# A change to a kernel

A Trainium2 kernel in raw Bass. Each change is traced through the code before it is run; then its result is given, and at the end why.

## The inputs

The reference program's inputs, by name, type and shape:

~~~text
L0_attn_x: float32 [16, 512, 128]
L0_attn_ln_g: float32 [128]
L0_attn_ln_b: float32 [128]
L0_attn_Wq: float32 [128, 128]
L0_attn_bq: float32 [128]
L0_attn_Wk: float32 [128, 128]
L0_attn_bk: float32 [128]
L0_attn_Wv: float32 [128, 128]
L0_attn_bv: float32 [128]
L0_attn_Wp: float32 [128, 128]
L0_attn_Wo: float32 [128, 128]
L0_attn_bo: float32 [128]
L0_attn_u_bias: float32 [16, 8]
L0_attn_v_bias: float32 [16, 8]
L0_ffn_k0: bool [256, 512]
L0_ffn_k1: bool [512, 512]
L0_ffn_k2: bool [512, 128]
L0_ffn_s0: float32 []
L0_ffn_s1: float32 []
L0_ffn_s2: float32 []
~~~

## The kernel

This version passes the check below. Parts that the changes do not touch are left out, as marked.

~~~python
from contextlib import ExitStack
import concourse.bass as bass
from concourse import mybir
ALU = mybir.AluOpType
ACT = mybir.ActivationFunctionType
F32 = mybir.dt.float32
F32R = mybir.dt.float32r
U8 = mybir.dt.uint8
P = 128
EPS = 1e-5
GROUP = 4
ROWS = 26
def attention_mlp(nc, x, consts, stack_w, wp, pe_t, k0, k1, k2, out):
    B, S, D = x.shape
    H, DH = 16, 8
    assert D == P and H * DH == P and S == 512 and k0.shape[1] == S
    NT = S // P
    UNITS = B * H
    GROUPS = H // GROUP
    F1, F2 = k0.shape[1], k1.shape[1]
    C1, C2 = F1 // P, F2 // P
    SCALE = float(DH) ** -0.5
    PITCH = S + 1
    SHIFT_H = 8
    CONTENT_LAG = 6
    TURN_H = 2 * CONTENT_LAG + 5
    VALUES_H = TURN_H + 1
    N_X = 4
    N_POS = 4
    N_SC = 6
    N_SHIFT = 6
    N_PT = 4
    N_ACT = 3
    shift = nc.dram_tensor("shift", [N_SHIFT, S * PITCH], F32, kind="Internal").ap()
    with ExitStack() as ctx:
        def sb(name, shape, dt=F32):
            return ctx.enter_context(nc.sbuf_tensor(name, shape, dt))
        def psum(name, shape):
            return ctx.enter_context(nc.psum_tensor(name, shape, F32))
        def sem(name):
            return ctx.enter_context(nc.semaphore(name))
        c_sb = sb("c_sb", [P, consts.shape[1]])
        at = [0]
        def const(width):
            at[0] += width
            return c_sb[:, at[0] - width:at[0]]
        id_sb = const(P)
        cols = const(8)
        G, BB, BO, S0, S1, S2, LOW_Q, LOW_K = (cols[:, i:i + 1] for i in range(8))
        bv_row = const(D)
        w_sb = {n: const(D) for n in ("v", "o")}
        bias_q = const(GROUPS)
        bk_rows = const(GROUPS * DH).rearrange("p (g d) -> p g d", d=DH)
        uk_rows = const(GROUPS * DH).rearrange("p (g d) -> p g d", d=DH)
        u_all = const(D).rearrange("p (h d) -> p h d", d=DH)
        v_all = const(D).rearrange("p (h d) -> p h d", d=DH)
        assert at[0] == consts.shape[1]
        stack_w_sb = sb("stack_w_sb", [P, 2, GROUPS * P])
        wq, wk = stack_w_sb[:, 0, :], stack_w_sb[:, 1, :]
        bias_k = sb("bias_k", [P, GROUPS])
        biased = sb("biased", [P, H, DH])
        by_bias = sb("by_bias", [P, 2, H])
        bk_uk = sb("bk_uk", [P, GROUPS, DH])
        col2 = sb("col2", [P, 2])
        w0 = sb("w0", [P, F1], F32R)
        w1 = sb("w1", [P, C1, F2], F32R)
        w2 = sb("w2", [P, C2, D], F32R)
# ... lines 68 to 76 left out
        z_t = sb("z_t", [P, S])
        z_q = sb("z_q", [P, S])
        QS = sb("q_stack", [P, GROUPS, S], F32R)
        KS = sb("k_stack", [P, GROUPS, S], F32R)
        PS = sb("p_stack", [P, GROUPS, S], F32R)
        v_sb = sb("v_sb", [P, 2, NT, H, DH + 1])
        pos_sb = sb("pos_sb", [P, N_POS, NT, PITCH])
        sc_sb = sb("sc_sb", [P, N_SC, NT, S])
# ... lines 85 to 90 left out
        wp_sb, pe_sb = o_t, heads[:, :, :, :].rearrange("p t h d -> p (t h d)")
# ... lines 92 to 100 left out
        ps_con = psum("ps_con", [P, 2, S])
        ps_pt = psum("ps_pt", [P, 2, S])
        ps_av = psum("ps_av", [P, 4, P])
        ps_job = psum("ps_job", [P, S])
        s_c = sem("s_c")
        s_w = sem("s_w")
        s_wb = sem("s_wb")
        s_ones = sem("s_ones")
        s_bias = sem("s_bias")
        s_wf = sem("s_wf")
        s_x = [sem(f"s_x{i}") for i in range(N_X)]
        s_chain = sem("s_chain")
        s_pool = sem("s_pool")
        s_bn = sem("s_bn")
        s_st = sem("s_st")
        s_rstd = sem("s_rstd")
        s_zt = sem("s_zt")
        s_x1, s_z = sem("s_x1n"), sem("s_z")
        s_job = sem("s_job")
        s_jev = sem("s_jev")
        s_hl = sem("s_hl")
        s_qs, s_ks, s_ps = sem("s_qs"), sem("s_ks"), sem("s_ps")
        s_pos, s_con = sem("s_pos"), sem("s_con")
# ... lines 124 to 126 left out
        s_ttr = sem("s_ttr")
        s_sub = sem("s_sub")
        s_pt = sem("s_pt")
        s_exp = sem("s_exp")
        s_av = sem("s_av")
        s_oev = sem("s_oev")
        s_out = sem("s_out")
        ONES = 4
        def wait(eng, s, n):
            if n > 0:
                eng.wait_ge(s, n)
        ORDER = []
        AT = {}
        def add(half, name, b, c=0, many=1):
            AT.setdefault(half, []).append((name, b, c, 0, many))
            for i in range(1, many):
                AT.setdefault(half + i, []).append((name, b, c, i, many))
        EARLY = ((-32, "TZ", 0), (-31, "PG", 0), (-30, "QG", 0), (0, "KG", 0), (1, "PG", 1), (1, "T1", 0),
                 (2, "QG", 1), (4, "PG", 2), (4, "L0", 0), (5, "L0", 1), (6, "KG", 1), (7, "PG", 3), (7, "L0", 2),
                 (8, "V", 0), (9, "QG", 2), (10, "KG", 2), (11, "L0", 3))
        FRONT = ((-16, "T1", 0), (-9, "TZ", 0), (-6, "V", 0), (-5, "QG", 0), (-3, "L0", 0), (-1, "KG", 0),
                 (1, "KG", 1), (2, "QG", 1), (3, "L0", 1), (7, "L0", 2), (9, "QG", 2), (10, "KG", 2), (11, "L0", 3))
        MIDDLE = ((12, "L1", 0, 2), (14, "KG", 3), (15, "QG", 3), (17, "L1", 1, 2), (20, "L1", 2, 2),
                  (24, "L1", 3, 2), (36, "L2", 0, 2), (38, "TO", 0), (40, "TO", 1))
        BACK = ((51, "TO", 2), (54, "TO", 3), (60, "TH", 0), (62, "WO", 0), (64, "TY", 0))
        END = ((46, "TO", 2), (51, "TO", 3), (52, "TH", 0), (53, "WO", 0), (54, "TY", 0))
        for b in range(B):
            for half, name, c, *many in (FRONT if b else EARLY) + MIDDLE + (BACK if b < B - 1 else END):
                add(32 * b + half, name, b, c, *many)
        STATS, NORM_X, NORM_Z = -50, -41, -27
        HALVES = range(-32, 2 * UNITS + 32)
        STEPS = range(-16, UNITS + 16)
        for h in HALVES:
            ORDER += [j[:3] for j in AT.get(h, []) if j[3] == j[4] - 1]
        JOB = {j: i + 1 for i, j in enumerate(ORDER)}
        def parts(h):
            return AT.get(h, [])
        def taken(h):
            return [j[:3] for j in AT.get(h, []) if j[3] == j[4] - 1]
        def job(name, b, c=0):
            return JOB[(name, b, c)] if b >= 0 else 0
        BANK = {("TZ", 0, 0): ps_pt[:, 0, :], ("QG", 0, 0): ps_pt[:, 1, :], ("PG", 0, 0): ps_con[:, 0, :],
                ("PG", 0, 1): ps_con[:, 1, :], ("PG", 0, 2): ps_con[:, 0, :], ("PG", 0, 3): ps_con[:, 1, :],
                ("KG", 0, 0): ps_pt[:, 0, :]}
        RAW = {("QG", 0, 0): sc_sb[:, 4, 0, :], ("KG", 0, 0): sc_sb[:, 4, 1, :], ("PG", 0, 0): sc_sb[:, 5, 0, :],
               ("PG", 0, 1): sc_sb[:, 5, 1, :], ("PG", 0, 2): sc_sb[:, 5, 2, :], ("PG", 0, 3): sc_sb[:, 5, 3, :]}
        SPLITS = ("T1", "L0", "L1", "QG", "KG")
        ACTS = {}
        for j in ORDER:
            if j[0] in SPLITS and j not in RAW:
                ACTS[j] = len(ACTS)
        def batch_at(h, half):
            b, rest = divmod(h - half, 32)
            return b if rest == 0 and 2 <= b < B else None
        def unit(n, lag):
            return n - lag if 0 <= n - lag < UNITS else None
        def half_of(h, lag):
            k = h - lag
            return divmod(k, 2) if 0 <= k < 2 * UNITS else (None, None)
        def blocks(h, lag):
            u, i = divmod(h - lag, 2)
            return [(v, t) for v, t in ((u - 1, i + 2), (u, i)) if 0 <= v < UNITS]
        def content_end(u):
            return 2 * u + 3 + 2 * CONTENT_LAG
        def score_halves(h):
            return min(max(h + 1, 0), 2 * UNITS + 2)
        def scored(h, lag):
            k = h - lag
            return 0 if k < 0 else min(k + 1, 2) + 2 * max(min(k, 2 * UNITS - 1) - 1, 0) \
                + min(max(k - 2 * UNITS + 1, 0), 2)
        def scale_rows(eng, b, k):
            src, dst = x_sb[:, b % N_X], (x1_sb, z_sb)[k]
            for t in range(NT):
                last = eng.tensor_scalar(dst[:, t, :], src[:, t, :], mv[:, t, 0:1], rstd[:, k, t:t + 1],
                                         ALU.subtract, ALU.mult)
            last.then_inc((s_x1, s_z)[k], 1)
        def chunks(flat):
            return flat.rearrange("(a q c) -> q a c", a=4, q=P // 4)
        block = ctx.enter_context(nc.Block())
        @block.sync
        def _(sp):
            def load_x(b):
                wait(sp, s_out, 16 * (b - N_X + 1))
                sp.dma_start(x_sb[:, b % N_X].rearrange("p t d -> p (t d)"), chunks(x[b].rearrange("s d -> (s d)"))) \
                  .then_inc(s_x[b % N_X], 16)
            load_x(0)
            sp.dma_start(stack_w_sb[:, :, :].rearrange("p a c -> p (a c)"), stack_w).then_inc(s_w, 16)
            for dst, src in ((k0_u8, k0), (k1_u8, k1), (k2_u8, k2)):
                sp.dma_start(dst, src.rearrange("(a p) n -> p a n", p=P)).then_inc(s_wb, 16)
            load_x(1)
            for n in STEPS:
                it, slot = n // 16, n % 16
                if it >= 2 and slot == 1:
                    sp.wait_ge(s_jev, job("TY", it - 2))
                    sp.dma_start(chunks(out[it - 2].rearrange("s d -> (s d)")),
                                 x_sb[:, (it - 2) % N_X].rearrange("p t d -> p (t d)")).then_inc(s_out, 16)
                if 0 <= it and it + 2 < B and slot == 4:
                    load_x(it + 2)
                u = unit(n, 1)
                if u is not None:
                    sp.wait_ge(s_pe, score_halves(2 * u + 3))
                    if u >= N_SHIFT:
                        v = u - N_SHIFT
                        sp.wait_ge(s_in[v % N_SC], 16 * (v // N_SC + 1))
                    sp.dma_start(chunks(shift[u % N_SHIFT]),
                                 pos_sb[:, u % N_POS].rearrange("p t c -> p (t c)")) \
                      .then_inc(s_out_w[u % N_POS], 16)
            sp.wait_ge(s_jev, job("TY", B - 1))
            sp.dma_start(chunks(out[B - 1].rearrange("s d -> (s d)")),
                         x_sb[:, (B - 1) % N_X].rearrange("p t d -> p (t d)")).then_inc(s_out, 16)
            sp.wait_ge(s_out, 16 * B)
        @block.gpsimd
        def _(pool):
            done = [0]
            def own(ins):
                done[0] += 1
                ins.then_inc(s_pool, 1)
                pool.wait_ge(s_pool, done[0])
            pool.memset(half_pow[:, :], -0.5).then_inc(s_ones, 1)
            pool.memset(pos_sb[:, :, :, 0:1], 0.0).then_inc(s_ones, 1)
            pool.memset(v_sb[:, :, :, :, DH:DH + 1], 1.0).then_inc(s_ones, 1)
            def scales(b):
                pool.wait_ge(s_st, b + 1)
                own(pool.tensor_scalar(var_eps[:, 1, :], mv[:, :, 1], 1.0 + EPS, EPS * EPS, ALU.mult, ALU.add))
                own(pool.tensor_tensor(rstd[:, 1, :], var_eps[:, 1, :], half_pow[:, :], ALU.pow))
                if b < 2:
                    pool.sem_inc(s_rstd, 1)
                own(pool.tensor_scalar(var_eps[:, 0, :], mv[:, :, 1], EPS, None, ALU.add))
                own(pool.tensor_tensor(rstd[:, 0, :], var_eps[:, 0, :], half_pow[:, :], ALU.pow))
                if b < 2:
                    pool.sem_inc(s_rstd, 1)
            def norm(b, k):
                wait(pool, s_job, job(("T1", "TZ")[k], b - 1))
                scale_rows(pool, b, k)
            def stack(dst, src, low, ready):
                own(pool.tensor_tensor(dst, src, low.broadcast_to([P, S]), ALU.mult))
                own(pool.tensor_tensor(dst, src, dst.bitcast(F32), ALU.subtract))
                pool.sem_inc(ready, 1)
            def split(name, b, c):
                k = ACTS[(name, b, c)]
                src = act_sb[:, k % N_ACT, :]
                pool.wait_ge(s_jev, job(name, b, c))
                if name in ("QG", "KG"):
                    dst, low, ready = {"QG": (QS, LOW_Q, s_qs), "KG": (KS, LOW_K, s_ks)}[name]
                    dst = dst[:, c, :]
                    if b == 0 and c == 1 and name == "QG":
                        pool.wait_ge(s_qs, 1)
                    if b > 0:
                        pool.wait_ge(s_con, scored(content_end(H * (b - 1) + GROUP * (c + 1) - 1), 2 * CONTENT_LAG))
                    own(pool.tensor_tensor(dst, src, low.broadcast_to([P, S]), ALU.mult))
                    pool.tensor_tensor(dst, src, dst.bitcast(F32), ALU.subtract).then_inc(s_hl, 1)
                    pool.wait_ge(s_hl, k + 1)
                    pool.sem_inc(ready, 1)
                else:
                    dst, read = {"T1": (x1_t[:, :, :], job("L0", b - 1, C1 - 1)),
                                 "L0": (h1[:, c], job("L1", b - 1, C2 - 1)),
                                 "L1": (h2[:, c], job("L2", b - 1))}[name]
                    wait(pool, s_job, read)
                    own(pool.tensor_copy(dst[:, 0, :], src))
                    pool.tensor_tensor(dst[:, 1, :], src, dst[:, 0, :].bitcast(F32), ALU.subtract) \
                        .then_inc(s_hl, 1)
            scales(0)
            pool.wait_ge(s_c, 16)
            for h in HALVES:
                for name, b, c in taken(h):
                    if (name, b, c) == ("KG", 0, 0):
                        pool.wait_ge(s_jev, job("KG", 0))
                        stack(KS[:, 0, :], RAW[("KG", 0, 0)], LOW_K, s_ks)
                    elif (name, b, c) in ACTS:
                        split(name, b, c)
                if h == 5:
                    scales(1)
                b = batch_at(h, NORM_X)
                if b is not None:
                    scales(b)
                    norm(b, 0)
# ... lines 303 to 306 left out
        def _(act):
            act.wait_ge(s_ones, ONES)
            act.activation(nmax[:, 0, :], half_pow[:, 0:NT], ACT.Identity, bias=0.0, scale=1.0)
            act.dma_start(c_sb[:, :], consts).then_inc(s_c, 16)
            act.dma_start(wp_sb[:, :], wp).then_inc(s_w, 16)
            act.dma_start(pe_sb[:, :], pe_t).then_inc(s_w, 16)
            act.wait_ge(s_c, 16)
            def take_job(name, b, c):
                k = job(name, b, c)
                if name in ("V", "TO", "WO", "TY"):
                    return
                act.wait_ge(s_job, k)
                if (name, b, c) == ("TZ", 0, 0):
                    act.activation(z_q[:, :], BANK[(name, b, c)], ACT.Identity, bias=BB, scale=G).then_inc(s_jev, 1)
                    return
                if (name, b, c) in RAW:
                    if name == "PG":
                        act.copy(RAW[(name, b, c)], BANK[(name, b, c)]).then_inc(s_jev, 1)
                        return
                    if name == "KG":
                        act.wait_ge(s_bias, 3)
                    bias = (bias_q, bias_k)[name == "KG"]
                    act.activation(RAW[(name, b, c)], BANK[(name, b, c)], ACT.Identity, bias=bias[:, c:c + 1],
                                   scale=1.0).then_inc(s_jev, 1)
                    if name == "QG":
                        act.activation(z_t[:, :].rearrange("d (a q t) -> d t q a", a=4, t=NT),
                                       BANK[("TZ", 0, 0)].rearrange("d (t q a) -> d t q a", a=4, t=NT),
                                       ACT.Identity, bias=BB, scale=G).then_inc(s_zt, 1)
                    return
                if name in SPLITS:
                    wait(act, s_hl, ACTS[(name, b, c)] - N_ACT + 1)
                    dst = act_sb[:, ACTS[(name, b, c)] % N_ACT, :]
                if name == "T1":
                    last = act.copy(dst, ps_job[:, :])
                elif name == "TH":
                    last = act.copy(o_t[:, :], ps_job[:, :])
                elif name == "TZ":
                    last = act.activation(z_q[:, :], ps_job[:, :], ACT.Identity, bias=BB, scale=G)
                elif name in ("QG", "KG"):
                    bias = (bias_q, bias_k)[name == "KG"]
                    last = act.activation(dst, ps_job[:, :], ACT.Identity, bias=bias[:, c:c + 1], scale=1.0)
                elif name in ("L0", "L1"):
                    if b == 0:
                        act.wait_ge(s_bias, 4)
                    k = ("L0", "L1").index(name)
                    last = act.activation(dst, ps_job[:, :], ACT.Relu, scale=col2[:, k:k + 1])
                else:
                    wait(act, s_job, job("TY", b - 1))
                    last = act.activation(y_t[:, :], ps_job[:, :], ACT.Identity, bias=BO, scale=S2)
                last.then_inc(s_jev, 1)
            for h in HALVES:
                u, i = half_of(h, SHIFT_H)
# ... lines 359 to 365 left out
                if todo:
# ... lines 367 to 371 left out
                    if len(to) == 2:
                        to = bass.AP(tensor=to[0].tensor, offset=to[0].offset,
                                     ap=[to[0].ap[0], [to[1].offset - to[0].offset, 2], [1, S]])
                        act.copy(to, ps_pos[:, :, :]).then_inc(s_pe, 1)
                    else:
                        act.copy(to[0], ps_pos[:, 0, :]).then_inc(s_pe, 1)
                u, i = half_of(h, TURN_H)
                if u is not None:
# ... lines 380 to 387 left out
                    take_job(*j)
                for name, b, c in taken(h - 1):
                    if name == "TZ" and b > 0:
                        act.wait_ge(s_jev, job("TZ", b))
                        act.copy(z_t[:, :].rearrange("d (a q t) -> d t q a", a=4, t=NT),
                                 z_q[:, :].rearrange("d (t q a) -> d t q a", a=4, t=NT)).then_inc(s_zt, 1)
        @block.vector
        def _(dve):
            done = [0]
            def own(ins):
                done[0] += 1
                ins.then_inc(s_chain, 1)
                dve.wait_ge(s_chain, done[0])
            dve.memset(ps_av[:, :, :], 0.0).then_inc(s_ones, 1)
            def norm_stats(b, part):
                src = x_sb[:, b % N_X]
                if part == 0:
                    dve.wait_ge(s_x[b % N_X], 16 * (b // N_X + 1))
                    wait(dve, s_x1, b)
                    wait(dve, s_z, b)
                for t in range(2 * part, 2 * part + 2) if part < 2 else ():
                    dve.bn_stats(stats[:, t, :], src[:, t, :]).then_inc(s_bn, 1)
                if part == 2:
                    dve.wait_ge(s_bn, NT * (b + 1))
                    for t in range(NT):
                        last = dve.bn_aggr(mv[:, t, :], stats[:, t, :])
                    last.then_inc(s_st, 1)
            def stack(dst, src, low, ready):
                own(dve.tensor_tensor(dst, src, low.broadcast_to([P, S]), ALU.mult))
                dve.tensor_tensor(dst, src, dst.bitcast(F32), ALU.subtract).then_inc(ready, 1)
            def take_job(name, b, c):
                if name not in ("V", "TO", "WO", "TY"):
                    return
                dve.wait_ge(s_job, job(name, b, c))
                if name == "V":
                    wait(dve, s_av, 2 * H * (b - 1))
                    last = dve.tensor_tensor(
                        v_sb[:, b % 2, :, :, 0:DH],
                        ps_job[:, :].rearrange("p (j h d) -> p j h d", j=NT, d=DH),
                        bv_row.rearrange("p (h d) -> p h d", d=DH).unsqueeze(1)
                        .broadcast_to([P, NT, H, DH]), ALU.add)
                elif name == "TO":
                    four = ps_job[:, :].rearrange("p (h t r) -> p h t r", h=GROUP, t=NT)
                    own(dve.reciprocal(r_sum[:, :, :], four[:, :, :, DH]))
                    last = dve.tensor_tensor(heads[:, :, GROUP * c:GROUP * (c + 1), :].rearrange("p t h d -> p h t d"),
                                             four[:, :, :, 0:DH],
                                             r_sum[:, :, :].unsqueeze(3).broadcast_to([P, GROUP, NT, DH]), ALU.mult)
                elif name == "WO":
                    last = dve.tensor_tensor(y_t[:, :], ps_job[:, :], y_t[:, :], ALU.add)
                else:
                    x_out = x_sb[:, b % N_X].rearrange("p t c -> p (t c)")
                    last = dve.tensor_tensor(x_out, ps_job[:, :], x_out, ALU.add)
                last.then_inc(s_jev, 1)
            for k in range(3):
                norm_stats(0, k)
            dve.wait_ge(s_rstd, 1)
            scale_rows(dve, 0, 1)
            dve.wait_ge(s_c, 16)
            dve.wait_ge(s_w, 48)
            def heads_first(w):
                return w.rearrange("p (h r) -> p h r", r=32)
            for i, (w, by) in enumerate(((wp_sb[:, :], v_all), (wk, u_all))):
                own(dve.tensor_tensor(biased[:, :, :], heads_first(w)[:, :, 0:DH], by, ALU.mult))
                own(dve.reduce_sum(by_bias[:, i, :], biased[:, :, :], axis=mybir.AxisListType.X))
                for r in (ROWS - 2, ROWS - 1):
                    last = dve.tensor_copy(heads_first(w)[:, :, r], by_bias[:, i, :])
                last.then_inc(s_bias, 1)
            own(dve.tensor_tensor(bk_uk[:, :, :], bk_rows, uk_rows, ALU.mult))
            dve.reduce_sum(bias_k[:, :], bk_uk[:, :, :], axis=mybir.AxisListType.X).then_inc(s_bias, 1)
            dve.tensor_scalar(col2[:, 0:2], cols[:, 3:5], 2.0, None, ALU.mult).then_inc(s_bias, 1)
            dve.wait_ge(s_wb, 48)
            half0 = y_t[:, :]
            dve.tensor_scalar(w0[:, :], k0_u8[:, 0, :], 2.0, None, ALU.mult)
            own(dve.tensor_scalar(half0, k0_u8[:, 1, :], 2.0, None, ALU.mult))
            dve.tensor_tensor(w0[:, :], w0[:, :].bitcast(F32), half0, ALU.subtract).then_inc(s_wf, 1)
            dve.wait_ge(s_jev, job("PG", 0, 0))
            stack(PS[:, 0, :], RAW[("PG", 0, 0)], LOW_K, s_ps)
            dve.wait_ge(s_jev, job("QG", 0, 0))
            stack(QS[:, 0, :], RAW[("QG", 0, 0)], LOW_Q, s_qs)
            dve.wait_ge(s_rstd, 2)
            scale_rows(dve, 0, 0)
            for h in HALVES:
                for name, b, c in taken(h):
                    if name == "PG" and c > 0:
                        dve.wait_ge(s_jev, job("PG", 0, c))
                        stack(PS[:, c, :], RAW[("PG", 0, c)], LOW_K, s_ps)
                if 2 <= h < 5:
                    norm_stats(1, h - 2)
                if h == 5:
                    dve.tensor_scalar(w1[:, :, :], k1_u8, 2.0, -1.0, ALU.mult, ALU.add).then_inc(s_wf, 1)
                    dve.tensor_scalar(w2[:, :, :], k2_u8, 2.0, -1.0, ALU.mult, ALU.add).then_inc(s_wf, 1)
                if h == 9:
                    dve.wait_ge(s_rstd, 4)
                    dve.wait_ge(s_job, job("T1", 0))
                    scale_rows(dve, 1, 0)
                    scale_rows(dve, 1, 1)
                o, i = half_of(h - 1, VALUES_H)
                if i == 1 and o % 4 == 3:
                    dve.wait_ge(s_av, 2 * (o + 1))
                    k = o // GROUP
                    if k >= 2:
                        dve.wait_ge(s_job, job("TO", (k - 2) // GROUPS, (k - 2) % GROUPS))
                    dve.tensor_copy(o_sb[:, k % 2, :, :], ps_av[:, :, :]).then_inc(s_oev, 1)
                todo = blocks(h, 2 * CONTENT_LAG)
                before = scored(h - 1, 2 * CONTENT_LAG)
# ... lines 493 to 502 left out
                for k, (m, t) in enumerate(todo):
                    dve.wait_ge(s_ttr, before + k + 1)
                    dve.tensor_scalar(sc_sb[:, m % N_SC, t, :], sc_sb[:, m % N_SC, t, :],
                                      nmax[:, m % N_SC, t:t + 1], None, ALU.subtract).then_inc(s_sub, 1)
                    if k == 0:
                        for j in taken(h):
                            take_job(*j)
                for k in range(3):
                    b = batch_at(h, STATS + k)
                    if b is not None:
                        norm_stats(b, k)
        @block.tensor
        def _(pe):
            pe.wait_ge(s_c, 16)
            pe.wait_ge(s_ones, ONES)
            def job_parts(name, b, c):
                out = BANK.get((name, b, c), ps_job[:, :])
                if name == "QG":
                    return [lambda: pe.matmul(out, wq[:, c * P:(c + 1) * P], z_q[:, :],
                                              start=True, stop=True)]
                if name in ("KG", "V"):
                    pe.wait_ge(s_zt, b + 1)
                if name == "KG":
                    return [lambda: pe.matmul(out, wk[:, c * P:(c + 1) * P], z_t[:, :],
                                              start=True, stop=True)]
                if name == "PG":
                    return [lambda: pe.matmul(out, wp_sb[:, c * P:(c + 1) * P], pe_sb[:, :],
                                              start=True, stop=True)]
                if name == "WO":
                    return [lambda: pe.matmul(ps_job[:, :], w_sb["o"], o_t[:, :], start=True, stop=True)]
                if name in ("T1", "TZ", "V", "TO", "TH", "TY"):
                    def block(t):
                        dst, cut = out[:, t * P:(t + 1) * P], slice(t * P, (t + 1) * P)
                        if name == "V":
                            return pe.matmul(dst, z_t[:, cut], w_sb["v"], start=True, stop=True)
                        if name == "TO":
                            if t == 0:
                                pe.wait_ge(s_oev, GROUPS * b + c + 1)
                            return pe.transpose(dst, o_sb[:, (GROUPS * b + c) % 2, t, :], id_sb)
                        if name == "TH":
                            return pe.transpose(dst, heads[:, t, :, :].rearrange("p h d -> p (h d)"), id_sb)
                        if name == "TY":
                            return pe.transpose(dst, y_t[:, cut], id_sb)
                        src, ready = ((x1_sb, s_x1), (z_sb, s_z))[name == "TZ"]
                        if t == 0:
                            pe.wait_ge(ready, b + 1)
                        return pe.transpose(dst, src[:, t, :], id_sb)
                    return [lambda t=t: block(t) for t in range(NT)]
                w, src, before = {"L0": (w0, x1_t[:, :, :].unsqueeze(1), [("T1", b, 0)]),
                                  "L1": (w1, h1, [("L0", b, a) for a in range(C1)]),
                                  "L2": (w2, h2, [("L1", b, a) for a in range(C2)])}[name]
                def product(a, hl):
                    if b == 0 and c == 0 and a == 0 and hl == 0:
                        pe.wait_ge(s_wf, {"L0": 1, "L1": 2, "L2": 3}[name])
                    if hl == 0:
                        pe.wait_ge(s_hl, ACTS[before[a]] + 1)
                    lhs = w[:, c * P:(c + 1) * P] if name == "L0" else w[:, a, c * P:(c + 1) * P]
                    return pe.matmul(ps_job[:, :], lhs, src[:, a, hl, :],
                                     start=(a == 0 and hl == 0), stop=(a == len(before) - 1 and hl == 1))
                return [lambda a=a, hl=hl: product(a, hl) for a in range(len(before)) for hl in range(2)]
            banked = [0]
            def do_job(name, b, c, part, many):
                k, todo = job(name, b, c), job_parts(name, b, c)
                first, end = (-(-len(todo) * i // many) for i in (part, part + 1))
                if part == 0 and (name, b, c) not in BANK:
                    wait(pe, s_jev, banked[0])
                    banked[0] = k
                if part == 0 and (name, b, c) in BANK:
                    if name in ("QG", "PG") and c == 0:
                        pe.wait_ge(s_w, 48)
                    if name == "PG":
                        pe.wait_ge(s_bias, 1)
                        if c >= 2:
                            pe.wait_ge(s_jev, job("PG", 0, c - 2))
                    if name == "QG":
                        pe.wait_ge(s_jev, job("TZ", 0))
                    if name == "KG":
                        pe.wait_ge(s_bias, 2)
                        pe.wait_ge(s_jev, job("TZ", 0))
                for i in range(first, end):
                    last = todo[i]()
                if end == len(todo):
                    last.then_inc(s_job, 1)
            def at(u):
                h = u % H
                base = 32 * (h % GROUP)
                return slice(base, base + ROWS), h // GROUP
            def positions(u, t, bank, last):
                b, (rows, g) = u // H, at(u)
                if t == 0 and u % GROUP == 0:
                    pe.wait_ge(s_qs, GROUPS * b + g + 1)
                    pe.wait_ge(s_ps, g + 1 if b == 0 else GROUPS)
                ins = pe.matmul(ps_pos[:, bank, :], QS[rows, g, t * P:(t + 1) * P], PS[rows, g, :],
                                start=True, stop=True)
                if last:
                    ins.then_inc(s_pos, 1)
            def content(u, t, bank, before):
                b, (rows, g) = u // H, at(u)
                if t == 0 and u % GROUP == 0:
                    pe.wait_ge(s_ks, GROUPS * b + g + 1)
                wait(pe, s_ttr, before)
                pe.matmul(ps_con[:, bank, :], QS[rows, g, t * P:(t + 1) * P], KS[rows, g, :],
                          start=True, stop=True).then_inc(s_con, 1)
            def turn(u, i):
                if i == 0:
                    pe.wait_ge(s_sub, scored(content_end(u) - 1, 2 * CONTENT_LAG) + 1)
                wait(pe, s_exp, 2 * u + i)
                for j in (2 * i, 2 * i + 1):
                    for t in range(NT):
                        last = pe.transpose(ps_pt[:, j % 2, t * P:(t + 1) * P],
                                            sc_sb[:, u % N_SC, t, j * P:(j + 1) * P], id_sb)
                last.then_inc(s_pt, 1)
            def values(u, i):
                b, h = u // H, u % H
                if i == 0:
                    if h == 0:
                        pe.wait_ge(s_jev, job("V", b))
                    if h % 4 == 0:
                        wait(pe, s_oev, u // 4)
                pe.wait_ge(s_exp, 2 * u + i + 1)
                for j in (2 * i, 2 * i + 1):
                    for t in range(NT):
                        last = pe.matmul(ps_av[32 * t:32 * t + DH + 1, h % 4, :], v_sb[:, b % 2, j, h, :],
                                         pt_sb[:, j, t * P:(t + 1) * P], start=(j == 0), stop=(j == NT - 1))
                last.then_inc(s_av, 1)
            for half in HALVES:
                pos, con = blocks(half, 0), blocks(half, 2 * CONTENT_LAG)
                bank = {v: k for k, v in enumerate(sorted(pos, key=lambda v: v[0] % N_POS))}
                if pos:
                    wait(pe, s_pe, score_halves(half - 1))
                for k in range(2):
                    if k < len(pos):
# ... lines 635 to 638 left out
                u, i = half_of(half, TURN_H)
                if u is not None:
                    turn(u, i)
                for j in parts(half):
                    do_job(*j)
                u, i = half_of(half, VALUES_H)
                if u is not None:
                    values(u, i)
def kernel(**inputs):
# ... lines 648 to 650 left out
    D, S, H, DH = 128, 512, 16, 8
    GR = H // GROUP
    def spread(a):
        a = np.asarray(a)
        lead = a.shape[:-1]
        o = np.zeros((*lead, H, 32), a.dtype)
        for piece in range(3):
            o[..., DH * piece:DH * piece + DH] = a.reshape(*lead, H, DH)
        return o.reshape(*lead, H * 32)
# ... lines 660 to 664 left out
    def every(a):
        return np.broadcast_to(np.asarray(a).reshape(1, -1), (D, np.asarray(a).size))
# ... lines 667 to 671 left out
    bias_q = np.where(ones_rows.reshape(-1) > 0, np.float32(1.0), spread(g["attn_bq"].reshape(1, D))[0])
# ... lines 673 to 681 left out
    def by_row(a):
        return np.ascontiguousarray(np.moveaxis(a.reshape(GR, D, -1), 0, 1)).reshape(D, -1)
# ... lines 684 to 697 left out
    for name, a in data.items():
        a = np.ascontiguousarray(a)
        arrays[f"in_{name}"] = a
        args.append(nc.dram_tensor(f"in_{name}", a.shape, mybir.dt.from_np(a.dtype), kind="ExternalInput").ap())
    out = nc.dram_tensor("out", g["attn_x"].shape, F32, kind="ExternalOutput").ap()
# ... lines 703 to 706 left out
~~~

## The check

Each version is built for the chip and then run in the instruction-level simulator with its race detector on. The run must end, and the outputs must be finite and agree with the reference within bounds. A version can fail by a data race, a semaphore race, a deadlock, NaN or inf, wrong values, a read of memory that it has not written, or a refusal by the build. The simulator fills memory that was never written with NaN and refuses most reads of bytes that still belong to an earlier tile.

## Change 1, to the kernel above

~~~diff
--- before.py
+++ after.py
@@ -61,6 +61,7 @@
         biased = sb("biased", [P, H, DH])
         by_bias = sb("by_bias", [P, 2, H])
         bk_uk = sb("bk_uk", [P, GROUPS, DH])
+        low_bias_q = sb("low_bias_q", [P, 1])
         col2 = sb("col2", [P, 2])
         w0 = sb("w0", [P, F1], F32R)
         w1 = sb("w1", [P, C1, F2], F32R)
@@ -103,10 +104,12 @@
         ps_av = psum("ps_av", [P, 4, P])
         ps_job = psum("ps_job", [P, S])
         s_c = sem("s_c")
-        s_w = sem("s_w")
+        s_wq, s_wk = sem("s_wq"), sem("s_wk")
+        s_wp = sem("s_wp")
         s_wb = sem("s_wb")
         s_ones = sem("s_ones")
         s_bias = sem("s_bias")
+        s_low = sem("s_low")
         s_wf = sem("s_wf")
         s_x = [sem(f"s_x{i}") for i in range(N_X)]
         s_chain = sem("s_chain")
@@ -131,7 +134,7 @@
         s_av = sem("s_av")
         s_oev = sem("s_oev")
         s_out = sem("s_out")
-        ONES = 4
+        ONES = 5
         def wait(eng, s, n):
             if n > 0:
                 eng.wait_ge(s, n)
@@ -141,13 +144,14 @@
             AT.setdefault(half, []).append((name, b, c, 0, many))
             for i in range(1, many):
                 AT.setdefault(half + i, []).append((name, b, c, i, many))
-        EARLY = ((-32, "TZ", 0), (-31, "PG", 0), (-30, "QG", 0), (0, "KG", 0), (1, "PG", 1), (1, "T1", 0),
-                 (2, "QG", 1), (4, "PG", 2), (4, "L0", 0), (5, "L0", 1), (6, "KG", 1), (7, "PG", 3), (7, "L0", 2),
-                 (8, "V", 0), (9, "QG", 2), (10, "KG", 2), (11, "L0", 3))
+        EARLY = ((-32, "TZ", 0), (-31, "QG", 0), (-30, "PG", 0), (0, "KG", 0), (1, "T1", 0), (1, "PG", 1),
+                 (2, "QG", 1), (3, "L0", 0), (4, "L0", 1), (4, "PG", 2), (5, "V", 0), (6, "L0", 2), (7, "KG", 1),
+                 (7, "PG", 3), (8, "L0", 3), (9, "QG", 2), (11, "KG", 2))
         FRONT = ((-16, "T1", 0), (-9, "TZ", 0), (-6, "V", 0), (-5, "QG", 0), (-3, "L0", 0), (-1, "KG", 0),
                  (1, "KG", 1), (2, "QG", 1), (3, "L0", 1), (7, "L0", 2), (9, "QG", 2), (10, "KG", 2), (11, "L0", 3))
         MIDDLE = ((12, "L1", 0, 2), (14, "KG", 3), (15, "QG", 3), (17, "L1", 1, 2), (20, "L1", 2, 2),
                   (24, "L1", 3, 2), (36, "L2", 0, 2), (38, "TO", 0), (40, "TO", 1))
+        WARM = {h: 2 for h in range(12)}
         BACK = ((51, "TO", 2), (54, "TO", 3), (60, "TH", 0), (62, "WO", 0), (64, "TY", 0))
         END = ((46, "TO", 2), (51, "TO", 3), (52, "TH", 0), (53, "WO", 0), (54, "TY", 0))
         for b in range(B):
@@ -167,13 +171,17 @@
             return JOB[(name, b, c)] if b >= 0 else 0
         BANK = {("TZ", 0, 0): ps_pt[:, 0, :], ("QG", 0, 0): ps_pt[:, 1, :], ("PG", 0, 0): ps_con[:, 0, :],
                 ("PG", 0, 1): ps_con[:, 1, :], ("PG", 0, 2): ps_con[:, 0, :], ("PG", 0, 3): ps_con[:, 1, :],
-                ("KG", 0, 0): ps_pt[:, 0, :]}
-        RAW = {("QG", 0, 0): sc_sb[:, 4, 0, :], ("KG", 0, 0): sc_sb[:, 4, 1, :], ("PG", 0, 0): sc_sb[:, 5, 0, :],
-               ("PG", 0, 1): sc_sb[:, 5, 1, :], ("PG", 0, 2): sc_sb[:, 5, 2, :], ("PG", 0, 3): sc_sb[:, 5, 3, :]}
+                ("KG", 0, 0): ps_pt[:, 0, :], ("QG", 0, 1): ps_pt[:, 1, :]}
+        EV = {}
+        for j in ORDER:
+            if j not in BANK or j[0] == "TZ":
+                EV[j] = len(EV) + 1
+        def ev(name, b, c=0):
+            return EV[(name, b, c)] if b >= 0 else 0
         SPLITS = ("T1", "L0", "L1", "QG", "KG")
         ACTS = {}
         for j in ORDER:
-            if j[0] in SPLITS and j not in RAW:
+            if j[0] in SPLITS and j not in BANK:
                 ACTS[j] = len(ACTS)
         def batch_at(h, half):
             b, rest = divmod(h - half, 32)
@@ -210,14 +218,16 @@
                 sp.dma_start(x_sb[:, b % N_X].rearrange("p t d -> p (t d)"), chunks(x[b].rearrange("s d -> (s d)"))) \
                   .then_inc(s_x[b % N_X], 16)
             load_x(0)
-            sp.dma_start(stack_w_sb[:, :, :].rearrange("p a c -> p (a c)"), stack_w).then_inc(s_w, 16)
+            sp.dma_start(wp_sb[:, :], wp).then_inc(s_wp, 16)
+            sp.dma_start(wq, stack_w[:, 0:GROUPS * P]).then_inc(s_wq, 16)
+            sp.dma_start(wk, stack_w[:, GROUPS * P:2 * GROUPS * P]).then_inc(s_wk, 16)
             for dst, src in ((k0_u8, k0), (k1_u8, k1), (k2_u8, k2)):
                 sp.dma_start(dst, src.rearrange("(a p) n -> p a n", p=P)).then_inc(s_wb, 16)
             load_x(1)
             for n in STEPS:
                 it, slot = n // 16, n % 16
                 if it >= 2 and slot == 1:
-                    sp.wait_ge(s_jev, job("TY", it - 2))
+                    sp.wait_ge(s_jev, ev("TY", it - 2))
                     sp.dma_start(chunks(out[it - 2].rearrange("s d -> (s d)")),
                                  x_sb[:, (it - 2) % N_X].rearrange("p t d -> p (t d)")).then_inc(s_out, 16)
                 if 0 <= it and it + 2 < B and slot == 4:
@@ -231,7 +241,7 @@
                     sp.dma_start(chunks(shift[u % N_SHIFT]),
                                  pos_sb[:, u % N_POS].rearrange("p t c -> p (t c)")) \
                       .then_inc(s_out_w[u % N_POS], 16)
-            sp.wait_ge(s_jev, job("TY", B - 1))
+            sp.wait_ge(s_jev, ev("TY", B - 1))
             sp.dma_start(chunks(out[B - 1].rearrange("s d -> (s d)")),
                          x_sb[:, (B - 1) % N_X].rearrange("p t d -> p (t d)")).then_inc(s_out, 16)
             sp.wait_ge(s_out, 16 * B)
@@ -258,19 +268,15 @@
             def norm(b, k):
                 wait(pool, s_job, job(("T1", "TZ")[k], b - 1))
                 scale_rows(pool, b, k)
-            def stack(dst, src, low, ready):
-                own(pool.tensor_tensor(dst, src, low.broadcast_to([P, S]), ALU.mult))
-                own(pool.tensor_tensor(dst, src, dst.bitcast(F32), ALU.subtract))
-                pool.sem_inc(ready, 1)
             def split(name, b, c):
                 k = ACTS[(name, b, c)]
                 src = act_sb[:, k % N_ACT, :]
-                pool.wait_ge(s_jev, job(name, b, c))
+                pool.wait_ge(s_jev, ev(name, b, c))
                 if name in ("QG", "KG"):
                     dst, low, ready = {"QG": (QS, LOW_Q, s_qs), "KG": (KS, LOW_K, s_ks)}[name]
                     dst = dst[:, c, :]
-                    if b == 0 and c == 1 and name == "QG":
-                        pool.wait_ge(s_qs, 1)
+                    if b == 0 and (name, c) in (("QG", 2), ("KG", 1)):
+                        pool.wait_ge(ready, c)
                     if b > 0:
                         pool.wait_ge(s_con, scored(content_end(H * (b - 1) + GROUP * (c + 1) - 1), 2 * CONTENT_LAG))
                     own(pool.tensor_tensor(dst, src, low.broadcast_to([P, S]), ALU.mult))
@@ -289,10 +295,7 @@
             pool.wait_ge(s_c, 16)
             for h in HALVES:
                 for name, b, c in taken(h):
-                    if (name, b, c) == ("KG", 0, 0):
-                        pool.wait_ge(s_jev, job("KG", 0))
-                        stack(KS[:, 0, :], RAW[("KG", 0, 0)], LOW_K, s_ks)
-                    elif (name, b, c) in ACTS:
+                    if (name, b, c) in ACTS:
                         split(name, b, c)
                 if h == 5:
                     scales(1)
@@ -308,30 +311,28 @@
             act.wait_ge(s_ones, ONES)
             act.activation(nmax[:, 0, :], half_pow[:, 0:NT], ACT.Identity, bias=0.0, scale=1.0)
             act.dma_start(c_sb[:, :], consts).then_inc(s_c, 16)
-            act.dma_start(wp_sb[:, :], wp).then_inc(s_w, 16)
-            act.dma_start(pe_sb[:, :], pe_t).then_inc(s_w, 16)
+            act.dma_start(pe_sb[:, :], pe_t).then_inc(s_wp, 16)
             act.wait_ge(s_c, 16)
             def take_job(name, b, c):
                 k = job(name, b, c)
                 if name in ("V", "TO", "WO", "TY"):
                     return
+                if (name, b, c) in BANK and c > 0 or (name, b) == ("KG", 0) and c == 0:
+                    return
                 act.wait_ge(s_job, k)
                 if (name, b, c) == ("TZ", 0, 0):
                     act.activation(z_q[:, :], BANK[(name, b, c)], ACT.Identity, bias=BB, scale=G).then_inc(s_jev, 1)
                     return
-                if (name, b, c) in RAW:
-                    if name == "PG":
-                        act.copy(RAW[(name, b, c)], BANK[(name, b, c)]).then_inc(s_jev, 1)
-                        return
-                    if name == "KG":
-                        act.wait_ge(s_bias, 3)
-                    bias = (bias_q, bias_k)[name == "KG"]
-                    act.activation(RAW[(name, b, c)], BANK[(name, b, c)], ACT.Identity, bias=bias[:, c:c + 1],
-                                   scale=1.0).then_inc(s_jev, 1)
-                    if name == "QG":
-                        act.activation(z_t[:, :].rearrange("d (a q t) -> d t q a", a=4, t=NT),
-                                       BANK[("TZ", 0, 0)].rearrange("d (t q a) -> d t q a", a=4, t=NT),
-                                       ACT.Identity, bias=BB, scale=G).then_inc(s_zt, 1)
+                if (name, b, c) == ("QG", 0, 0):
+                    act.wait_ge(s_bias, 1)
+                    act.activation(QS[:, 0, :], BANK[(name, b, c)], ACT.Identity, bias=low_bias_q[:, 0:1],
+                                   scale=LOW_Q).then_inc(s_low, 1)
+                    return
+                if (name, b, c) == ("PG", 0, 0):
+                    act.activation(PS[:, 0, :], BANK[(name, b, c)], ACT.Identity, scale=LOW_K).then_inc(s_low, 1)
+                    act.activation(z_t[:, :].rearrange("d (a q t) -> d t q a", a=4, t=NT),
+                                   BANK[("TZ", 0, 0)].rearrange("d (t q a) -> d t q a", a=4, t=NT),
+                                   ACT.Identity, bias=BB, scale=G).then_inc(s_zt, 1)
                     return
                 if name in SPLITS:
                     wait(act, s_hl, ACTS[(name, b, c)] - N_ACT + 1)
@@ -343,11 +344,13 @@
                 elif name == "TZ":
                     last = act.activation(z_q[:, :], ps_job[:, :], ACT.Identity, bias=BB, scale=G)
                 elif name in ("QG", "KG"):
+                    if b == 0 and name == "KG":
+                        act.wait_ge(s_bias, 4)
                     bias = (bias_q, bias_k)[name == "KG"]
                     last = act.activation(dst, ps_job[:, :], ACT.Identity, bias=bias[:, c:c + 1], scale=1.0)
                 elif name in ("L0", "L1"):
                     if b == 0:
-                        act.wait_ge(s_bias, 4)
+                        act.wait_ge(s_bias, 5)
                     k = ("L0", "L1").index(name)
                     last = act.activation(dst, ps_job[:, :], ACT.Relu, scale=col2[:, k:k + 1])
                 else:
@@ -388,7 +391,7 @@
                     take_job(*j)
                 for name, b, c in taken(h - 1):
                     if name == "TZ" and b > 0:
-                        act.wait_ge(s_jev, job("TZ", b))
+                        act.wait_ge(s_jev, ev("TZ", b))
                         act.copy(z_t[:, :].rearrange("d (a q t) -> d t q a", a=4, t=NT),
                                  z_q[:, :].rearrange("d (t q a) -> d t q a", a=4, t=NT)).then_inc(s_zt, 1)
         @block.vector
@@ -398,6 +401,7 @@
                 done[0] += 1
                 ins.then_inc(s_chain, 1)
                 dve.wait_ge(s_chain, done[0])
+            dve.memset(KS[:, GROUPS - 1, :].bitcast(F32), 0.0).then_inc(s_ones, 1)
             dve.memset(ps_av[:, :, :], 0.0).then_inc(s_ones, 1)
             def norm_stats(b, part):
                 src = x_sb[:, b % N_X]
@@ -412,9 +416,13 @@
                     for t in range(NT):
                         last = dve.bn_aggr(mv[:, t, :], stats[:, t, :])
                     last.then_inc(s_st, 1)
-            def stack(dst, src, low, ready):
-                own(dve.tensor_tensor(dst, src, low.broadcast_to([P, S]), ALU.mult))
-                dve.tensor_tensor(dst, src, dst.bitcast(F32), ALU.subtract).then_inc(ready, 1)
+            def stack(dst, src, bias, low, ready):
+                if bias is None:
+                    own(dve.tensor_tensor(dst, src, low.broadcast_to([P, S]), ALU.mult))
+                    dve.tensor_tensor(dst, src, dst.bitcast(F32), ALU.subtract).then_inc(ready, 1)
+                else:
+                    own(dve.tensor_scalar(dst, src, bias, low, ALU.add, ALU.mult))
+                    dve.scalar_tensor_tensor(dst, src, bias, dst.bitcast(F32), ALU.add, ALU.subtract).then_inc(ready, 1)
             def take_job(name, b, c):
                 if name not in ("V", "TO", "WO", "TY"):
                     return
@@ -443,10 +451,11 @@
             dve.wait_ge(s_rstd, 1)
             scale_rows(dve, 0, 1)
             dve.wait_ge(s_c, 16)
-            dve.wait_ge(s_w, 48)
+            dve.tensor_tensor(low_bias_q[:, :], bias_q[:, 0:1], LOW_Q, ALU.mult).then_inc(s_bias, 1)
             def heads_first(w):
                 return w.rearrange("p (h r) -> p h r", r=32)
-            for i, (w, by) in enumerate(((wp_sb[:, :], v_all), (wk, u_all))):
+            for i, (w, by, landed, n) in enumerate(((wp_sb[:, :], v_all, s_wp, 32), (wk, u_all, s_wk, 16))):
+                dve.wait_ge(landed, n)
                 own(dve.tensor_tensor(biased[:, :, :], heads_first(w)[:, :, 0:DH], by, ALU.mult))
                 own(dve.reduce_sum(by_bias[:, i, :], biased[:, :, :], axis=mybir.AxisListType.X))
                 for r in (ROWS - 2, ROWS - 1):
@@ -455,22 +464,27 @@
             own(dve.tensor_tensor(bk_uk[:, :, :], bk_rows, uk_rows, ALU.mult))
             dve.reduce_sum(bias_k[:, :], bk_uk[:, :, :], axis=mybir.AxisListType.X).then_inc(s_bias, 1)
             dve.tensor_scalar(col2[:, 0:2], cols[:, 3:5], 2.0, None, ALU.mult).then_inc(s_bias, 1)
+            dve.wait_ge(s_low, 1)
+            dve.scalar_tensor_tensor(QS[:, 0, :], BANK[("QG", 0, 0)], bias_q[:, 0:1], QS[:, 0, :].bitcast(F32),
+                                     ALU.add, ALU.subtract).then_inc(s_qs, 1)
+            dve.wait_ge(s_low, 2)
+            dve.tensor_tensor(PS[:, 0, :], BANK[("PG", 0, 0)], PS[:, 0, :].bitcast(F32), ALU.subtract).then_inc(s_ps, 1)
+            dve.wait_ge(s_rstd, 2)
+            scale_rows(dve, 0, 0)
             dve.wait_ge(s_wb, 48)
             half0 = y_t[:, :]
             dve.tensor_scalar(w0[:, :], k0_u8[:, 0, :], 2.0, None, ALU.mult)
             own(dve.tensor_scalar(half0, k0_u8[:, 1, :], 2.0, None, ALU.mult))
             dve.tensor_tensor(w0[:, :], w0[:, :].bitcast(F32), half0, ALU.subtract).then_inc(s_wf, 1)
-            dve.wait_ge(s_jev, job("PG", 0, 0))
-            stack(PS[:, 0, :], RAW[("PG", 0, 0)], LOW_K, s_ps)
-            dve.wait_ge(s_jev, job("QG", 0, 0))
-            stack(QS[:, 0, :], RAW[("QG", 0, 0)], LOW_Q, s_qs)
-            dve.wait_ge(s_rstd, 2)
-            scale_rows(dve, 0, 0)
             for h in HALVES:
                 for name, b, c in taken(h):
-                    if name == "PG" and c > 0:
-                        dve.wait_ge(s_jev, job("PG", 0, c))
-                        stack(PS[:, c, :], RAW[("PG", 0, c)], LOW_K, s_ps)
+                    if (name, b, c) in BANK and (c > 0 or name == "KG"):
+                        dve.wait_ge(s_job, job(name, b, c))
+                        dst, bias, low, ready = {"PG": (PS, None, LOW_K, s_ps), "QG": (QS, bias_q, LOW_Q, s_qs),
+                                                 "KG": (KS, bias_k, LOW_K, s_ks)}[name]
+                        if name == "KG":
+                            dve.wait_ge(s_bias, 4)
+                        stack(dst[:, c, :], BANK[(name, b, c)], bias if bias is None else bias[:, c:c + 1], low, ready)
                 if 2 <= h < 5:
                     norm_stats(1, h - 2)
                 if h == 5:
@@ -513,8 +527,13 @@
                         norm_stats(b, k)
         @block.tensor
         def _(pe):
+            pe.wait_ge(s_ones, ONES)
+            def warm(n):
+                for i in range(n):
+                    pe.matmul(ps_av[:, :, :].rearrange("p h c -> p (h c)"), KS[:, GROUPS - 1, 0:P],
+                              KS[:, GROUPS - 1, :], start=True, stop=True)
+            warm(16)
             pe.wait_ge(s_c, 16)
-            pe.wait_ge(s_ones, ONES)
             def job_parts(name, b, c):
                 out = BANK.get((name, b, c), ps_job[:, :])
                 if name == "QG":
@@ -566,19 +585,22 @@
                 first, end = (-(-len(todo) * i // many) for i in (part, part + 1))
                 if part == 0 and (name, b, c) not in BANK:
                     wait(pe, s_jev, banked[0])
-                    banked[0] = k
+                    banked[0] = ev(name, b, c)
                 if part == 0 and (name, b, c) in BANK:
-                    if name in ("QG", "PG") and c == 0:
-                        pe.wait_ge(s_w, 48)
-                    if name == "PG":
-                        pe.wait_ge(s_bias, 1)
-                        if c >= 2:
-                            pe.wait_ge(s_jev, job("PG", 0, c - 2))
-                    if name == "QG":
-                        pe.wait_ge(s_jev, job("TZ", 0))
+                    if name == "PG" and c == 0:
+                        warm(2)
+                        pe.wait_ge(s_wp, 32)
+                        pe.wait_ge(s_bias, 2)
+                    if name == "PG" and c >= 2:
+                        pe.wait_ge(s_ps, c - 1)
+                    if name == "QG" and c == 0:
+                        warm(3)
+                        pe.wait_ge(s_wq, 16)
+                        pe.wait_ge(s_jev, ev("TZ", 0))
+                    if name == "QG" and c == 1:
+                        pe.wait_ge(s_qs, 1)
                     if name == "KG":
-                        pe.wait_ge(s_bias, 2)
-                        pe.wait_ge(s_jev, job("TZ", 0))
+                        pe.wait_ge(s_bias, 3)
                 for i in range(first, end):
                     last = todo[i]()
                 if end == len(todo):
@@ -598,6 +620,8 @@
                     ins.then_inc(s_pos, 1)
             def content(u, t, bank, before):
                 b, (rows, g) = u // H, at(u)
+                if t == 0 and u == 0:
+                    pe.wait_ge(s_ps, GROUPS)
                 if t == 0 and u % GROUP == 0:
                     pe.wait_ge(s_ks, GROUPS * b + g + 1)
                 wait(pe, s_ttr, before)
@@ -616,7 +640,7 @@
                 b, h = u // H, u % H
                 if i == 0:
                     if h == 0:
-                        pe.wait_ge(s_jev, job("V", b))
+                        pe.wait_ge(s_jev, ev("V", b))
                     if h % 4 == 0:
                         wait(pe, s_oev, u // 4)
                 pe.wait_ge(s_exp, 2 * u + i + 1)
@@ -641,6 +665,9 @@
                     turn(u, i)
                 for j in parts(half):
                     do_job(*j)
+                if half == -30:
+                    warm(6)
+                warm(WARM.get(half, 0))
                 u, i = half_of(half, VALUES_H)
                 if u is not None:
                     values(u, i)
~~~

### Trace

1. Diff hunks in order.
- `low_bias_q` [P,1] is added to SBUF.
- `s_w` splits into `s_wq`, `s_wk`, `s_wp`; `s_low` is new; `ONES` goes 4 to 5.
- `EARLY` is reordered; `WARM` gives 2 for halves 0..11.
- `RAW` goes; `("QG",0,1)` joins `BANK` on `ps_pt[:,1]`; `EV` numbers the `s_jev` increments.
- SP loads `wp`, `wq`, `wk`; its `s_jev` waits use `ev`.
- Pool loses `stack`; `split` gets new waits on `ready`.
- ACT writes the first halves of `QS[:,0]` and `PS[:,0]`, and then `z_t`.
- DVE zeroes `KS[:,3]`, makes `low_bias_q`, finishes the stacks from PSUM.
- PE runs `warm` into `ps_av`; its waits move to the new semaphores; `content` waits on `s_ps`.

2. `EV` numbering. Every job outside `BANK`, plus TZ(0), counts. TZ(0) is 1 and T1(0) is 2, both incremented by ACT. L0(0)=3, L0(1)=4, V(0)=5 (DVE), L0(2)=6, KG(1)=7, L0(3)=8, QG(2)=9, KG(2)=10. Can ACT and DVE increments swap? `wait(pe, s_jev, banked[0])` holds each next non-bank job until the previous one is evacuated, so V cannot pass L0(1). Jobs QG(0), PG(all), KG(0) and QG(1) no longer increment `s_jev`: their ACT branches use `s_low` or return, and the DVE stack increments `ready`. The count agrees for middle and last batches, where nothing is in `BANK`; the final SP wait is `ev("TY", B - 1)`, the last entry.

3. Loads. `s_wp` gets 16 from SP's `wp` and 16 from ACT's `pe_t`; both readers wait for 32, so no partial sum is accepted. `wq` has its own 16, awaited by PE before QG(0). `wk` is awaited by DVE, which edits its columns and raises `s_bias`; PE's KG(0) waits `s_bias` 3. Destination `wq` is [P,512], as is `stack_w[:, 0:512]`. Bytes are owned before each first read.

4. `s_bias`, all from DVE: 1 low_bias_q, 2 `wp_sb`, 3 `wk`, 4 `bias_k`, 5 `col2`. Readers: ACT QG(0) waits 1, PE PG(0) 2, PE KG(0) 3, ACT KG(1) 4, DVE KG(0) 4, ACT L0 5. All match.

5. QG(0). PE writes `ps_pt[:,1]` after `ev("TZ",0)`=1. ACT writes `QS[:,0]` as scale·raw + low bias, then `s_low`=1. DVE waits 1, computes raw + bias minus the stored value, `s_qs`=1. Is the value unchanged? With a 0/1 mask, which the old multiply by `low` and the names suggest, ACT's single-rounded fma gives raw+bias or 0, the same sum DVE forms; the lines that fill the mask are left out. For PSUM, the two engines read bank `ps_pt[:,1]` one after the other. The `scalar_tensor_tensor` has one PSUM tensor and one SBUF tensor, within the one-PSUM-input limit the Trainium skill states.

6. PG(0). ACT waits job 3, writes `PS[:,0]`, `s_low`=2; DVE waits 2 and reads `ps_con[:,0]`. ACT meanwhile reads `ps_pt[:,0]` for `z_t`, a different bank. Can KG(0) overwrite `ps_pt[:,0]` under that read? `job_parts` issues `pe.wait_ge(s_zt, b + 1)` before the KG matmul, and the `z_t` activation raises it. Closed.

7. Bank reuse. QG(1) into `ps_pt[:,1]` waits `s_qs` 1, after DVE's read. PG(2) waits `s_ps` 1 (PG(0) read), PG(3) waits 2 (PG(1) read). At half 12 content takes `ps_con` only after `s_ps` 4. Turn at half 17 takes both `ps_pt` banks: KG(0)'s read is covered by `s_ks` 1 in content(0), QG(1)'s by `s_qs` 2 in positions(4), half 8. All precede it on PE.

8. Semaphores with two incrementers. `s_qs`: DVE gives 1 and 2, pool's QG(2) waits 2 before adding. `s_ks`: DVE gives 1, pool's KG(1) waits 1. `s_ps` and `s_low` have one incrementer each. For `s_hl` the order is T1, L0(0), L0(1), L0(2), KG(1), L0(3), QG(2), KG(2), as in `ACTS`, all on pool.

9. Deadlock at the start. DVE needs `s_low` 1 before its loop: ACT needs `s_job` 2 and `s_bias` 1; PE needs TZ, from `scale_rows(dve, 0, 1)`, earlier on DVE. `s_low` 2 needs `s_wp` and `s_bias` 2, also earlier. T1 at half 1 needs `scale_rows(dve, 0, 0)`, before the loop. L0(0) at half 3 needs `s_wf` 1 and pool's T1 split. No loop back.

10. V moves from half 8 to 5. The printed `take_job` on DVE runs under `todo`, empty at half 5 as it was at 8 (`blocks(8, 12)` gives none). Lines 493 to 502 are left out and must serve that case in the old version; nothing in V depends on 8. DVE's norm and `w1` work at half 5 waits on nothing later than PE's L0(1). Pool's `scales(1)` at 5 needs `s_st` 2, issued by DVE at half 4.

11. Same-engine neighbours on DVE. KG(0) reads `bias_k` through a pointer scalar; `dve.wait_ge(s_bias, 4)` covers the write, which the Trainium skill says queue order alone does not. The biased stack's first op is under `own`, so the second reads completed bytes. The moved `scale_rows` reads `rstd` after `s_rstd` 2.

12. `warm`. It reads `KS[:,3]`, zeroed by DVE and counted in `s_ones` 5, and overwrites all 512 columns of `ps_av` with zeros. Bank: 4·128·4 = 2048 bytes, one bank. Can it destroy attention sums? The last `warm` is in half 11; values begin at half 18 with `start=(j == 0)`. Does KG(3) write `KS[:,3]` under a read? It is split at half 14 after `s_jev`, which follows `s_job` from PE, after all warm matmuls; the Trainium skill says matmuls complete in program order. The rows values never writes stay finite, at zero.

13. Is an F32R operand filled by an F32 memset legal? The bitcast keeps size and alignment, and zero is exact in either format. The Trainium skill does not say whether a builder checks rounding of such an operand; this stays a small build risk.

14. Removal of `RAW`: slots 4 and 5 of `sc_sb` lose writers, so hazards shrink. `wp_sb` and `pe_sb` alias `o_t` and `heads`; their overwrites at TO and TH wait on later `s_job` values, after PG(3).

15. Weighing: no ordering gap appears. The riskiest access is KG(0) into `ps_pt[:,0]` while ACT still turns it into `z_t`, closed by `pe.wait_ge(s_zt, b + 1)`. The remaining doubts are the build's view of the memset operand and the left-out DVE lines. The forecast is a pass.

Verdict before the run: it passes the check (chance of passing: 77 in 100).

### Result

The version passed the check. It also gave the right result on a Trainium2 chip.

## Why change 1 passed

A near version failed with a data race:

~~~text
RaceCondition: Single-core race (core 0)
READ(k_stack) without proper synchronization with prior op WRITE(k_stack) which is Pool instruction #44, but this READ is only synchronized with Pool instructions through #40.
Prior Instruction I-975 :  PL TensorTensor wait:S[s_pool]>=22 out=[dt.float32r@k_stack_set+1024:[[2048, 128], [1, 512]]] in=[dt.float32@act_sb_set+512:[[1536, 128], [1, 512]], dt.float32@k_stack_set+1024:[[2048, 128], [1, 512]]] op=AluOpType.subtract  update:S[s_hl]++1
[cut]
~~~

From that version to this one:

~~~diff
--- before.py
+++ after.py
@@ -147,5 +147,5 @@
         EARLY = ((-32, "TZ", 0), (-31, "QG", 0), (-30, "PG", 0), (0, "KG", 0), (1, "T1", 0), (1, "PG", 1),
                  (2, "QG", 1), (3, "L0", 0), (4, "L0", 1), (4, "PG", 2), (5, "V", 0), (6, "L0", 2), (7, "KG", 1),
-                 (7, "PG", 3), (8, "L0", 3), (9, "QG", 2), (22, "KG", 2))
+                 (7, "PG", 3), (8, "L0", 3), (9, "QG", 2), (11, "KG", 2))
         FRONT = ((-16, "T1", 0), (-9, "TZ", 0), (-6, "V", 0), (-5, "QG", 0), (-3, "L0", 0), (-1, "KG", 0),
                  (1, "KG", 1), (2, "QG", 1), (3, "L0", 1), (7, "L0", 2), (9, "QG", 2), (10, "KG", 2), (11, "L0", 3))
~~~

The easiest place to break is the reordered `EARLY`. `content` names a K group only by a count: `pe.wait_ge(s_ks, GROUPS * b + g + 1)`. For batch 0, group 2, that is `s_ks` 3, so the third increment must belong to KG(2). DVE's KG(0) gives 1, and Pool's `split` gives the rest in the order in which the jobs are taken: KG(1) at half 7, KG(2) at 11, KG(3) at 14 in `MIDDLE`. `pool.wait_ge(s_hl, k + 1)` before `pool.sem_inc(ready, 1)` makes each increment follow its write. So 3 means that group 2 is written before `content` for unit 8 reads it, at half 28.

The near version has `(22, "KG", 2)`. KG(3) at half 14 is then the third increment and KG(2) the fourth, so the same wait can pass while group 2 is unwritten. The message fits: the Pool subtract writes `k_stack_set+1024`, and 1024 = 2·512 is group 2; the read is synchronized only through Pool #40, not #44. The reading instruction is cut off; it is likely the `content` matmul. The line that decides is `(11, "KG", 2)`, which keeps the groups in order. The rule comes from the code's counting.

The trace in hindsight. The forecast was right. Step 8 came nearest: it has KG(1) before KG(2) in its list and serializes DVE's and Pool's `s_ks` increments. It did not follow KG(2) and KG(3) to the group that `content` awaits, so the closest risk was left unclosed; step 15 named KG(0) in `ps_pt[:,0]` instead, a real guard but another hazard.

Step 10 is false in "DVE's norm and `w1` work at half 5": `if 2 <= h < 5` puts `norm_stats(1, ...)` at halves 2, 3 and 4; only the `w1` and `w2` work is at 5. Step 10 also rested on left-out lines for V, and step 5 on a mask whose filling is left out. The result settles step 13's build doubt and V's evacuation for this schedule.

To carry over. When jobs are reordered and a consumer waits for a group by a cumulative count, check that the groups' increments still come in the order of their indices, across every schedule table that feeds the count.
